# A change to a kernel

A Trainium2 kernel in raw Bass. Each change is traced through the code before it is run; then its result is given, and at the end why.

## The inputs

From the reference program:

~~~python
kernel_name = 'mk_gnn_preln_d1_gnn_r16_673c24'
~~~

The reference program's inputs, by name, type and shape:

~~~text
x: float32 [1024, 512]
src: int32 [16384]
dst: int32 [16384]
L0_gnn_cond: float32 [16, 256, 512]
L0_gnn_bn_w: float32 [512]
L0_gnn_bn_b: float32 [512]
L0_gnn_gcn_in_w: float32 [512, 512]
L0_gnn_gcn_in_b: float32 [512]
L0_gnn_gcn_out_w: float32 [512, 512]
L0_gnn_gcn_out_b: float32 [512]
L0_gnn_Wq: float32 [4, 512, 512]
L0_gnn_Wk: float32 [4, 512, 512]
L0_gnn_Wv: float32 [4, 512, 512]
L0_gnn_Wo: float32 [4, 512, 512]
L0_gnn_ln2_w: float32 [4, 512]
L0_gnn_ln2_b: float32 [4, 512]
L0_gnn_ln3_w: float32 [4, 512]
L0_gnn_ln3_b: float32 [4, 512]
L0_gnn_geglu_w: float32 [4, 512, 4096]
L0_gnn_geglu_b: float32 [4, 4096]
L0_gnn_ffo_w: float32 [4, 2048, 512]
L0_gnn_ffo_b: float32 [4, 512]
~~~

## The kernel

This version passes the check below. Parts that the changes do not touch are left out, as marked.

~~~python
import concourse.bass as bass
from concourse import mybir
from contextlib import ExitStack
def gnn_preln_kernel(
    nc: bass.Bass,
    x: bass.AP,
    src: bass.AP,
    dst: bass.AP,
    condT: bass.AP,
    pieces: bass.AP,
    cols: bass.AP,
    rows: bass.AP,
    out: bass.AP,
):
# ... lines 15 to 22 left out
    P = 128
    N, D = x.shape
    NT, KC = N // P, D // P
# ... lines 26 to 28 left out
    E = src.shape[0] * src.shape[1]
    CHUNKS = E // P
    HALF = N // 2
# ... lines 32 to 35 left out
    FIRST_PIECES = 10
    COL = {"bn_w": 0, "bn_b": 4, "ln2_w": 8, "ln2_b": 24, "ln3_w": 40, "ln3_b": 56, "geglu_b": 72}
    EPS = 1e-5
    FLUSHES = 3
# ... lines 40 to 47 stand in the diff
    Q_SCALE = 0.125
    assert NT == GROUPS and L * 32 == 128 and FLUSH * FLUSHES == CHUNKS + NT - 1 and CHUNKS == P
    assert MID_LOW == MID_HIGH
    assert P * SHIFT * MINUS == -(MID_LOW + DIGIT * MID_HIGH) and FLUSH * P + 1 <= 2 * MID_LOW + 1
    assert (FLUSH * P + 1) * DIGIT - DIGIT * MID_HIGH - MID_LOW < 2.0 ** 24 and MID_LOW + DIGIT * MID_HIGH < 2.0 ** 24
    with ExitStack() as ctx:
        def sb(name, shape, dt, where=ctx):
            return where.enter_context(nc.sbuf_tensor(name, shape, dt))
        def sem(name):
            return ctx.enter_context(nc.semaphore(name))
# ... lines 58 to 76 left out
        x_stats = sb("x_stats", [P, NT, 6], f32)
        x_mv = sb("x_mv", [P, NT, 2], f32)
# ... lines 79 to 98 left out
        (h,), (oh_s, oh_d, iota0, iota1, shift, minus, before, ones16, ind, ge, per_col, need_row), (_, raw0) = overlay(
            [("h", [P, NT, D], f32)],
            [("oh_s", [P, RING, P], f16), ("oh_d", [P, RING, HALF], f16), ("iota0", [P, SLOTS + 1], f16),
             ("iota1", [P, HALF], f16), ("shift", [P, HALF], f16), ("minus", [P, P], f16),
# ... lines 103 to 105 left out
        (w_hi,), (_, dig_h, xs_a) = overlay(
            [("w_hi", [P, 4, KC, D], f32r)],
            [("over_wq_hi", [P, KC, D], f32), ("dig_h", [P, NT, HALF], f32), ("xs_a", [P, NT // 2, D], f32)])
        (w_lo,), (_, dig_l, xs_b) = overlay(
            [("w_lo", [P, 4, KC, D], f32r)],
            [("over_wq_lo", [P, KC, D], f32), ("dig_l", [P, NT, HALF], f32), ("xs_b", [P, NT // 2, D], f32)])
        (at_hi,), cond, xT3 = overlay(
            [("at_hi", [P, NT, N], f32r)],
            [(f"cond{s}_{part}", [P, KC, 2 * M], f32r) for s in range(2) for part in ("hi", "lo")],
            [(f"xT3{s}_{part}", [P, KC, HALF], f32r) for s in range(2) for part in ("hi", "lo")])
# ... lines 116 to 122 left out
        (x0T,), (oh_s2, oh_d2), (at16,), (xs_2,), (kT_hi, kT_lo, pT), (wf_hi, wf_lo) = overlay(
            [("x0T", [P, KC, N], f32)],
            [("oh_s2", [P, RING, P], f16), ("oh_d2", [P, RING, HALF], f16)],
# ... lines 126 to 130 left out
        (d_low, d_high), (xs_hi,), (at16b,), (pe_, pn, q_sb, z2, xT2_hi, xT2_lo), (f0_hi, f0_lo) = overlay(
            [("d_low", [P, CHUNKS, 32], f16), ("d_high", [P, 32, CHUNKS], f16)],
# ... lines 133 to 141 left out
        (ends_i, low_i, pay, d5, chunk, lane, srt, bank_i), (qbd_hi, qbd_lo), (gel, ff) = overlay(
            [("ends_i", [P, 2, CHUNKS], i32), ("low_i", [P, CHUNKS], i32), ("pay", [P, 2, CHUNKS], f32),
             ("d5", [P, 2, CHUNKS], f16), ("chunk", [P, CHUNKS], f32),
             ("lane", [P, CHUNKS], f32), ("srt", [P, 4, SLOTS], f32), ("bank_i", [P, SLOTS], i32)],
# ... lines 146 to 151 left out
        strip = ind[:, :, :].rearrange("p b n -> p (b n)")[:, 0:HALF + 3 * P]
        one_of = [ind[:, 3, :], ind[:, 7, :]]
        upto = dig_l[:, 0, :].bitcast(f16).rearrange("p (b n) -> p b n", n=P)
        d5_i = dig_l[:, 1, 0:2 * CHUNKS].bitcast(i32).rearrange("p (a n) -> p a n", a=2)
        blk_i = dig_l[:, 2, 0:CHUNKS].bitcast(i32)
# ... lines 157 to 176 left out
        def low_of(t):
            return dig_l[:, t, 0:HALF // 2].bitcast(i16)
        def low_sum(t):
            return counts[:, t, 0:HALF // 2].bitcast(i16)
# ... lines 181 to 187 left out
        pos, chunk_up = ps[:, 7, 0:CHUNKS], ps[:, 7, CHUNKS:2 * CHUNKS]
# ... lines 189 to 197 left out
        ends_ok, ind_ok, d5_ok, pay_ok = sem("ends_ok"), sem("ind_ok"), sem("d5_ok"), sem("pay_ok")
        col_mm, col_ok, upto_ok, n_mm, need_ok = (sem("col_mm"), sem("col_ok"), sem("upto_ok"), sem("n_mm"),
                                                  sem("need_ok"))
        strip_ok, a_acc = sem("strip_ok"), sem("a_acc")
        start_mm, start_ok, rank_mm, pos_ok = sem("start_mm"), sem("start_ok"), sem("rank_mm"), sem("pos_ok")
        code_ok, square_ok = sem("code_ok"), sem("square_ok")
        ge_ok, ge_mm, bank_ok, srt_ok = sem("ge_ok"), sem("ge_mm"), sem("bank_ok"), sem("srt_ok")
        d_apart_ok, d_oh_ok, b_ln, b_rs = sem("d_apart_ok"), sem("d_oh_ok"), sem("b_ln"), sem("b_rs")
# ... lines 206 to 212 stand in the diff
        a_digit, a_low, a_dec = sem("a_digit"), sem("a_low"), sem("a_dec")
        xs_lo_odd, agg_half = sem("xs_lo_odd"), sem("agg_half")
        deg_mm, deg_ok, dinv_ok = sem("deg_mm"), sem("deg_ok"), sem("dinv_ok")
        g_mm, xs_ok, xs_hi_ok, xs_lo_ok, agg_mm, gcn_ok = (
            sem("g_mm"), sem("xs_ok"), sem("xs_hi_ok"), sem("xs_lo_ok"), sem("agg_mm"), sem("gcn_ok"))
        hT_mm = sem("hT_mm")
        w_hi_ok, w_ok = sem("w_hi_ok"), sem("w_ok")
# ... lines 220 to 244 left out
        def attn_place(part, which, half):
            return (w_hi, w_lo)[part][:, which, 2 * half:2 * half + 2, :].rearrange("p k n -> p (k n)")
        def up_place(part, a, r):
            return (wg_hi, wg_lo)[part][:, a, 2 * r:2 * r + 2].rearrange("p k v n -> p (k v n)")
        def mlp_place(part, j, a, s):
            if s == 0:
                return (wf_hi, wf_lo)[part][:, a].rearrange("p c n -> p (c n)")
            if s == 3 or (isinstance(j, int) and 2 * j + a == MG - 1):
                return attn_place(part, j, a)
            return up_place(part, 1 - a, s - 1)
        @block.sync
        def _(sp):
            sp.dma_start(ends_i[:, 0, :], src).then_inc(ends_in, 16)
            sp.dma_start(ends_i[:, 1, :], dst).then_inc(ends_in, 16)
            for half in range(2):
                r = slice(half * NT // 2, (half + 1) * NT // 2)
                sp.dma_start(x1[:, r, :], x.rearrange("(t p) d -> p t d", p=P)[:, r, :]).then_inc(x_in[half], 16)
            sp.dma_start(cols_sb[:, :], cols).then_inc(cols_in, 16)
            sp.dma_start(bias_row[:, :], rows[0:1, :].partition_broadcast(P)).then_inc(row_in, 16)
            def piece(n, slot, first=False):
                if not first:
                    sp.wait_ge(w_ok, n - 1)
# ... lines 267 to 273 left out
            sp.wait_ge(oh_used, CHUNKS + FLUSH * FLUSHES)
# ... lines 275 to 282 left out
            sp.wait_ge(w_ok, FIRST_PIECES)
# ... lines 284 to 290 left out
            with sp.Fori(0, L) as l:
# ... lines 292 to 295 left out
                with sp.Fori(0, MG // 2) as j:
                    for a in range(2):
                        for r in range(4):
                            n = FIRST_PIECES + PIECES * l + 8 * j + 4 * a + r
                            sp.wait_ge(w_ok, n - 1)
# ... lines 301 to 303 left out
                sp.wait_ge(w_ok, FIRST_PIECES + PIECES * l + PIECES)
# ... lines 305 to 309 left out
            sp.wait_ge(w_ok, FIRST_PIECES + PIECES * L)
            for half, buf in enumerate((xs_a, xs_b)):
                r = slice(half * NT // 2, (half + 1) * NT // 2)
                sp.dma_start(buf[:, :, :], x.rearrange("(t p) d -> p t d", p=P)[:, r, :])\
                  .then_inc(res_in[half], 16)
            for t in range(NT):
                sp.wait_ge(res_ok, t + 1)
# ... lines 317 to 321 left out
        def _(pool):
# ... lines 323 to 330 left out
            pool.iota(iota0[:, :], pattern=[[1, SLOTS + 1]], base=0, channel_multiplier=0,
# ... lines 332 to 334 left out
            pool.iota(iota1[:, :], pattern=[[1, HALF]], base=1, channel_multiplier=0,
# ... lines 336 to 339 left out
                wait_apart(pool, ln, 2 * k + 2)
                pool.tensor_scalar(veps[:, :], mv[:, 1:2], EPS, None, ALU.add).then_inc(rs, 1)
                pool.wait_ge(rs, 2 * k + 1)
                pool.tensor_tensor(rstd[:, :], veps[:, :], mhalf[:, 0:1], ALU.pow).then_inc(rs, 1)
# ... lines 344 to 357 stand in the diff
                pool.tensor_scalar(x_veps[:, part], x_mv[:, part, 1], EPS, None, ALU.add).then_inc(x_rs, 1)
                pool.wait_ge(x_rs, 4 * half + 1)
                pool.tensor_tensor(x_rstd[:, part], x_veps[:, part], mhalf[:, part], ALU.pow).then_inc(x_rs, 1)
                pool.wait_ge(x_rs, 4 * half + 2)
# ... lines 362 to 367 stand in the diff
            pool.tensor_tensor(x_veps[:, KC:2 * KC], x_veps[:, 0:KC], mhalf[:, 0:KC], ALU.pow).then_inc(b_rs, 1)
            pool.wait_ge(deg_ok, 1)
            pool.tensor_tensor(dinv[:, :], deg[:, :], mhalf[:, :], ALU.pow).then_inc(dinv_ok, 1)
# ... lines 371 to 373 left out
            def xs_split(use, step):
                for t in range(0, NT, step):
                    pool.wait_ge(xs_hi_ok, NT * use + t + 1)
                    pool.tensor_tensor(xs_lo[:, t, :], xs_of(use, t), bits(xs_hi[:, t, :]), ALU.subtract)\
# ... lines 378 to 381 left out
            with pool.Fori(0, L) as l:
                norm0 = 2 * NT * l
                def x2_low(g):
                    pool.wait_ge(x2_hi_ok, GROUPS * l + g + 1)
                    pool.tensor_tensor(xT2_lo[:, :, :].rearrange("p k n -> p (k n)"), full[:, 0, :],
                                       bits(xT2_hi[:, :, :].rearrange("p k n -> p (k n)")),
                                       ALU.subtract).then_inc(x2_ok, 1)
# ... lines 389 to 394 left out
                def x3_low(t):
                    r = slice(t % 4 * P, (t % 4 + 1) * P)
                    pool.wait_ge(x3_hi_ok, NT * l + t + 1)
                    for ks in (slice(0, 2), slice(2, KC)):
                        last = pool.tensor_tensor(xT3_lo[t // 4][:, ks, r],
                                                  full[:, t % 2, :].rearrange("p (k n) -> p k n", n=P)[:, ks, :],
                                                  bits(xT3_hi[t // 4][:, ks, r]), ALU.subtract)
                    last.then_inc(x3_ok, 1)
                def f_low(j, a, s):
                    half, c = s // 2, s % 2
                    pool.wait_ge(f_hi_ok, 32 * l + 8 * j + 4 * a + s + 1)
                    pool.tensor_tensor(f_lo[a][:, c, half * HALF:(half + 1) * HALF], ff[:, s % 2, :],
                                       bits(f_hi[a][:, c, half * HALF:(half + 1) * HALF]),
                                       ALU.subtract).then_inc(f_ok, 1)
                def weights_low(j, a, s):
                    w_low(FIRST_PIECES + PIECES * l + 8 * j + 4 * a + 2 + s, s % 2,
# ... lines 411 to 437 left out
            for t in range(NT):
                pool.wait_ge(y_hi, KC + t + 1)
                pool.tensor_tensor(yT_lo[:, :, t * P:(t + 1) * P],
                                   full[:, t % 2, :].rearrange("p (k n) -> p k n", n=P),
                                   bits(yT_hi[:, :, t * P:(t + 1) * P]), ALU.subtract).then_inc(y_lo, 1)
            xs_split(1, 2)
        @block.scalar
        def _(act):
            def w_high(n, slot, place):
                wait_apart(act, stage_in[slot], 8 * n + (16 if slot == 0 else 8))
                act.activation(place, stage[:, slot, :], ACT.Copy).then_inc(w_hi_ok, 1)
            def cond_high(n, slot, part, raw):
                act.activation(cond_hi[slot][:, 2 * part:2 * part + 2, :].rearrange("p k n -> p (k n)"), raw[:, part, :],
                               ACT.Copy).then_inc(c_hi, 1)
            act.wait_ge(col_mm, 1)
            act.activation(per_col[:, :], ps[:, 0, 0:NT], ACT.Copy).then_inc(col_ok, 1)
            act.activation(deg[:, :], ps[:, 0, 0:NT], ACT.Copy).then_inc(col_ok, 1)
# ... lines 455 to 460 left out
            act.activation(need[0:NT, :], ps[0:NT, 1, 0:1], ACT.Copy, scale=1.0 / P, bias=(P - 1) / 2 / P)\
                .then_inc(need_ok, 1)
            act.wait_ge(need_ok, 1)
            act.activation(need[0:NT, :], need[0:NT, :], ACT.Copy, bias=ROUND).then_inc(need_ok, 1)
# ... lines 465 to 474 stand in the diff
                               bias=x_nm[:, t:t + 1]).then_inc(x0_ok, 1)
            def x0T_of(t):
                act.wait_ge(x0_mm, t + 1)
                act.activation(x0T[:, :, t * P:(t + 1) * P],
                               ps[:, 4 + t % 4, :].rearrange("p (k n) -> p k n", n=P), ACT.Relu)\
                    .then_inc(x0T_ok, 1)
            def y_high(k):
                act.wait_ge(bn_ok, 3)
                act.activation(yT_hi[:, k, :], x0T[:, k, :], ACT.Identity, scale=bn[:, k:k + 1],
                               bias=bn[:, KC + k:KC + k + 1]).then_inc(y_hi, 1)
            def y_by_scalar(k):
                act.activation(y_place(k), x0T[:, k, :], ACT.Identity, scale=bn[:, k:k + 1],
                               bias=bn[:, KC + k:KC + k + 1]).then_inc(y_far, 1)
            def xs_high(use, t):
                act.wait_ge(xs_ok, NT * use + t + 1)
                act.activation(xs_hi[:, t, :], xs_of(use, t), ACT.Copy).then_inc(xs_hi_ok, 1)
            def xs_of_g(t):
                act.wait_ge(g_mm, t + 1)
                act.activation(xs_of(0, t), ps[:, 4 + t % 4, :], ACT.Identity, scale=dinv[:, t:t + 1])\
                    .then_inc(xs_ok, 1)
                xs_high(0, t)
            def sign(c):
                if c >= RING:
                    act.wait_ge(oh_used, c - RING + 1)
# ... lines 499 to 525 stand in the diff
                    if f == 2:
                        act.wait_ge(a_acc, 2 * t + 2)
                    act.activation(place[t], ps[:, t, :], ACT.Copy, bias=ROUND, scale=1 / DIGIT).then_inc(a_digit, 1)
                def high(t):
                    act.wait_ge(a_dec, t + 1)
                    act.activation(at_hi[:, t, :], at16[:, t, :], ACT.Copy, bias=FLUSHES * MID_LOW)\
                        .then_inc(a_hi, 1)
                act.wait_ge(oh_used, CHUNKS + FLUSH * (f + 1))
# ... lines 534 to 540 left out
            def code_square(j):
                if j >= 2 * RING:
                    act.wait_ge(oh_used, CHUNKS + j - 2 * RING + 1)
                act.activation(ring_of(j)[0][:, j % RING, :], iota0[:, 0:P], ACT.Square, bias=minus_of[:, j:j + 1])\
                    .then_inc(square_ok, 1)
            def code_weigh(j):
                place = ring_of(j)[0][:, j % RING, :]
                act.wait_ge(square_ok, codes_by_scalar(j))
                act.activation(place, place, ACT.Relu, scale=-DIGIT, bias=srt[:, 2, j:j + 1])\
                    .then_inc(code_ok, 1)
            act.wait_ge(srt_ok, 9)
            for f in range(FLUSHES):
                coded = [j for j in range(FLUSH * f, FLUSH * (f + 1)) if coded_by_scalar(j)]
                code_square(coded[0])
                for j, ahead in zip(coded, coded[1:]):
                    code_square(ahead)
                    code_weigh(j)
                    if f == 1 and j == coded[len(coded) // 2]:
                        for n in range(2, 4):
                            w_high(n, n % 2, attn_place(0, 0, n % 2))
# ... lines 561 to 563 left out
            for n in range(4, FIRST_PIECES):
                w_high(n, n % 2, attn_place(0, (n - 2) // 2, n % 2))
# ... lines 566 to 571 left out
            with act.Fori(0, L) as l:
                def raw_here(n):
                    wait_apart(act, raw_in, 16 * GROUPS * l + 16 * n + 16)
                def v_high(u, mc, slot, bank=V_BANK):
                    act.wait_ge(v_mm, u + 1)
                    act.activation(v_hi[:, slot, mc, :], ps[:, bank, :], ACT.Copy).then_inc(v_hi_ok, 1)
                def k_high(u):
                    act.wait_ge(k_mm, u + 1)
                    act.activation(kT_hi[:, :], ps[:, K_BANK, :], ACT.Copy).then_inc(k_hi_ok, 1)
                def x2_high(g):
                    act.wait_ge(full2_ok, g + 1)
                    act.activation(xT2_hi[:, :, :].rearrange("p k n -> p (k n)"), full[:, 0, :], ACT.Copy)\
                        .then_inc(x2_hi_ok, 1)
                def q_copy(g):
                    act.wait_ge(q_mm, g + 1)
                    act.activation(q_sb[:, :], ps[:, Y_BANK, :], ACT.Copy, scale=Q_SCALE).then_inc(q_ok, 1)
                def q_high(g):
                    act.wait_ge(qt_mm, g + 1)
                    for e in range(2):
                        r = slice(64 * e, 64 * e + 64)
                        last = act.activation(
                            qbd_hi[r, :, :, r],
                            ps[r, X_BANK, :].rearrange("d (p b n) -> d p b n", p=PAIRS, b=2), ACT.Copy)
                    last.then_inc(qb_hi_ok, 1)
                def o_high(g):
                    act.wait_ge(o_part_ok, 2 + PAIRS * g + PAIRS)
                    act.activation(oT_hi[:, :, :], o_full[:, :, :], ACT.Copy).then_inc(o_hi_ok, 1)
                def x3_high(t):
                    act.wait_ge(t3_mm, NT * l + t + 1)
                    wait_apart(act, x3_ok, NT * l + t + 1)
                    for k in range(KC):
                        last = act.activation(full[:, t % 2, k * P:(k + 1) * P],
                                              ps[:, T3_BANK[t], k * P:(k + 1) * P], ACT.Identity,
                                              scale=cols_sb[:, bass.ds(COL["ln3_w"] + KC * l + k, 1)],
                                              bias=cols_sb[:, bass.ds(COL["ln3_b"] + KC * l + k, 1)])
                    last.then_inc(full3_ok, 1)
                    act.wait_ge(full3_ok, NT * l + t + 1)
                    act.activation(xT3_hi[t // 4][:, :, t % 4 * P:(t % 4 + 1) * P],
                                   full[:, t % 2, :].rearrange("p (k n) -> p k n", n=P), ACT.Copy)\
                        .then_inc(x3_hi_ok, 1)
                def up_high(r):
                    w_high(FIRST_PIECES + PIECES * l + r, r, up_place(0, 0, r))
                def unit(u, g, p, par, last=False, first=False, opens_last=False):
                    if first:
# ... lines 616 to 618 left out
                    for b in range(2):
                        e = act.activation(pe_[:, b, :], ps[:, S_BANK, b * M:(b + 1) * M], ACT.Exp,
                                           bias=nmx[:, b:b + 1], accum_out=rsum[:, b:b + 1])
                    e.then_inc(exp_ok, 1)
                    if not (first or last and p == 3):
# ... lines 624 to 632 left out
                    if p == 0 and not first:
# ... lines 634 to 641 left out
                    act.activation(pT[:, :, 0, :], ps[:, T_BANK, :].rearrange("p (c n) -> p c n", n=P),
                                   ACT.Copy)\
# ... lines 644 to 683 left out
                def gelu(j, a, s, weights=True):
                    b = COL["geglu_b"] + 32 * l + 16 + 4 * j + 2 * a + s % 2
                    wait_apart(act, u_mm, 32 * l + 8 * j + 4 * a + s + 1)
                    act.activation(gel[:, s % 2, :], ps[:, step_bank(j, a, s, 1), :], ACT.Gelu,
                                   bias=cols_sb[:, bass.ds(b, 1)]).then_inc(gel_ok, 1)
                    if weights:
                        w_high(FIRST_PIECES + PIECES * l + 8 * j + 4 * a + 2 + s, s % 2, mlp_place(0, j, a, s))
                def f_high(j, a, s):
                    half, c = s // 2, s % 2
                    act.wait_ge(ff_ok, 32 * l + 8 * j + 4 * a + s + 1)
                    act.activation(f_hi[a][:, c, half * HALF:(half + 1) * HALF], ff[:, s % 2, :], ACT.Copy)\
# ... lines 695 to 717 left out
            act.wait_ge(w_ok, FIRST_PIECES + PIECES * L)
            act.wait_ge(c_lo, 2 * GROUPS * L + 2)
            for t in range(NT):
                act.wait_ge(bnf_ok, 2 + t + 1)
                act.activation(yT_hi[:, :, t * P:(t + 1) * P],
                               full[:, t % 2, :].rearrange("p (k n) -> p k n", n=P), ACT.Copy)\
                    .then_inc(y_hi, 1)
            act.wait_ge(at_in, 16)
            for t in range(NT):
                act.activation(at_hi[:, t, :], at16b[:, t, :], ACT.Copy, bias=FLUSHES * MID_LOW)\
# ... lines 728 to 733 left out
            for t in range(NT):
                act.wait_ge(res_in[t // (NT // 2)], 16)
                act.activation(z_end(t), x_end(t), ACT.Identity, scale=x_rstd[:, t:t + 1], bias=x_nm[:, t:t + 1])\
                    .then_inc(x_end_ok, 1)
        @block.vector
        def _(dve):
            dve.sem_inc(o_part_ok, 2)
            dve.sem_inc(h_att, 1)
            def norm_stats(k, parts):
                for n, part in enumerate(parts):
                    st = dve.bn_stats(stats[:, n, :], part)
                st.then_inc(ln, 1)
                wait_apart(dve, ln, 2 * k + 1)
                dve.bn_aggr(mv[:, :], stats[:, 0:len(parts), :].rearrange("p a s -> p (a s)"))\
# ... lines 748 to 762 left out
            for b in range(NT):
                last = dve.tensor_scalar(ind[:, b, :], blk_i, float(b), None, ALU.is_equal)
            last.then_inc(ind_ok, 1)
            dve.wait_ge(ends_ok, 4)
            dve.tensor_copy(d5[:, :, :], d5_i).then_inc(d5_ok, 1)
            dve.tensor_scalar(pay_half[:, :, 1], ends_i[:, 1, :], 1.0, -0.5, ALU.add, ALU.mult).then_inc(pay_ok, 1)
            dve.tensor_scalar(pay_half[:, :, 0], low_i[:, :], -0.5, None, ALU.mult).then_inc(pay_ok, 1)
            dve.tensor_scalar(lane_of, iota1[:, 0:P], P + 0.5, None, ALU.subtract).then_inc(pay_ok, 1)
            def x_stats_of(half):
                tiles = range(half * NT // 2, (half + 1) * NT // 2)
                dve.wait_ge(x_in[half], 16)
                if half:
                    dve.wait_ge(x_ln, NT)
                for t in tiles:
                    dve.bn_stats(x_stats[:, t, :], x1[:, t, :]).then_inc(x_ln, 1)
                dve.wait_ge(x_ln, NT * half + NT // 2)
                for t in tiles:
                    dve.bn_aggr(x_mv[:, t, :], x_stats[:, t, :]).then_inc(x_ln, 1)
            x_stats_of(0)
            dve.wait_ge(start_mm, 1)
            dve.tensor_scalar(start_c[:, :], ps[:, 1, NT:2 * NT], float(P), (P - 1) / 2, ALU.mult, ALU.subtract)\
# ... lines 784 to 790 left out
            last.then_inc(pos_ok, 1)
            dve.wait_ge(pos_ok, 1)
            dve.tensor_reduce(pos, pos_in.rearrange("p b c -> p c b"), AX.X, ALU.add).then_inc(pos_ok, 1)
            dve.wait_ge(pos_ok, 2)
            dve.tensor_scalar(chunk_up, pos, 1.0 / P, ROUND, ALU.mult, ALU.add).then_inc(pos_ok, 1)
            dve.wait_ge(pos_ok, 3)
            dve.tensor_scalar(chunk[:, :], chunk_up, ROUND, 0.5, ALU.subtract, ALU.add).then_inc(pos_ok, 1)
            dve.wait_ge(pos_ok, 4)
            dve.scalar_tensor_tensor(lane[:, :], chunk[:, :], -float(P), pos, ALU.mult, ALU.add).then_inc(pos_ok, 1)
            def strips():
                dve.memset(strip[:, 0:3 * P], 0.0).then_inc(strip_ok, 1)
                dve.tensor_scalar(strip[:, 3 * P:], iota1[:, :], index[:, 0:1], None, ALU.is_equal).then_inc(strip_ok, 1)
                dve.tensor_scalar(one_of[1], iota1[:, 0:P], index[:, 0:1], DIGIT, ALU.is_equal, ALU.mult)\
                    .then_inc(strip_ok, 1)
            def z1_by_vector(t):
# ... lines 806 to 821 stand in the diff
                sc, sh = bn[:, 0:KC], bn[:, KC:2 * KC]
                dve.tensor_tensor(sc, x_veps[:, KC:2 * KC], cols_sb[:, COL["bn_w"]:COL["bn_w"] + KC], ALU.mult)\
                    .then_inc(bn_ok, 1)
                dve.wait_ge(bn_ok, 1)
                dve.tensor_tensor(sh, x_mv[:, 0:KC, 0], sc, ALU.mult).then_inc(bn_ok, 1)
                dve.wait_ge(bn_ok, 2)
                dve.tensor_tensor(sh, cols_sb[:, COL["bn_b"]:COL["bn_b"] + KC], sh, ALU.subtract).then_inc(bn_ok, 1)
            def scatter(c):
                if c >= RING:
                    dve.wait_ge(oh_used, c - RING + 1)
                dve.tensor_scalar(oh_d[:, c % RING, 2 * P:4 * P].bitcast(f32), lane_of, lane[:, c:c + 1],
                                  pay_word[:, c:c + 1], ALU.is_equal, ALU.mult).then_inc(oh_ok, 1)
            def cond_low(n, slot, part, raw):
                wait_apart(dve, c_hi, 2 * n + part + 1)
                place = slice(2 * part, 2 * part + 2)
                dve.tensor_tensor(cond_lo[slot][:, place, :].rearrange("p k n -> p (k n)"), raw[:, part, :],
                                  bits(cond_hi[slot][:, place, :].rearrange("p k n -> p (k n)")), ALU.subtract)\
                    .then_inc(c_lo, 1)
            def xs_low(t):
                dve.wait_ge(xs_hi_ok, t + 1)
                dve.tensor_tensor(xs_lo[:, t, :], xs_of(0, t), bits(xs_hi[:, t, :]), ALU.subtract).then_inc(xs_lo_ok, 1)
            def first_w_low(n):
                dve.wait_ge(w_hi_ok, n + 1)
# ... lines 845 to 855 stand in the diff
                    .then_inc(bnf_ok, 1)
            def y_low(k):
                if k < 2:
                    dve.wait_ge(bnf_ok, k + 1)
                else:
# ... lines 861 to 893 stand in the diff
                    last.then_inc(deg_ok, 1)
                if c == 40:
                    strips()
                    dve.tensor_scalar(ge[0:NT, :], iota0[0:NT, 0:SLOTS], first_c[0:NT, 0:1], None, ALU.is_ge)\
                        .then_inc(ge_ok, 1)
                if c == 64:
# ... lines 900 to 907 stand in the diff
            dve.tensor_copy(to, ps[:, 0, 0:SLOTS]).then_inc(srt_ok, 1)
            dve.tensor_copy(of, ps[:, 1, 0:SLOTS]).then_inc(srt_ok, 1)
            dve.wait_ge(srt_ok, 2)
            dve.tensor_tensor(to_1, ps[:, 0, 1:SLOTS + 1], to, ALU.subtract).then_inc(srt_ok, 1)
            dve.tensor_tensor(of, ps[:, 1, 1:SLOTS + 1], of, ALU.subtract).then_inc(srt_ok, 1)
            dve.wait_ge(srt_ok, 4)
            dve.tensor_scalar(upper, to_1, HALF + 1.0, None, ALU.is_ge).then_inc(srt_ok, 1)
            dve.tensor_scalar(w, to_1, 1.0, None, ALU.is_ge).then_inc(srt_ok, 1)
            dve.wait_ge(srt_ok, 6)
            dve.scalar_tensor_tensor(to, upper, -float(HALF), to_1, ALU.mult, ALU.add).then_inc(srt_ok, 1)
# ... lines 918 to 920 left out
            def one_hots(j):
                n, slot = CHUNKS + j, j % RING
# ... lines 923 to 925 left out
                if not coded_by_scalar(j):
                    dve.tensor_scalar(s_place[:, slot, :], iota0[:, 0:P], of[:, j:j + 1], w[:, j:j + 1],
                                      ALU.is_equal, ALU.mult)
                dve.tensor_scalar(d_place[:, slot, :], iota1[:, :], to[:, j:j + 1], None, ALU.is_equal)\
                    .then_inc(oh_ok, 1)
            def take_low(f, t):
                dve.wait_ge(a_digit, NT * f + t + 1)
                if f == 0:
                    dve.scalar_tensor_tensor(low_sum(t), digit(counts[:, t, HALF:N]), -DIGIT, ps[:, t, :],
# ... lines 935 to 938 left out
            def add_middle(t):
                low, high = low_sum(t), counts[:, t, HALF:N]
# ... lines 941 to 943 left out
            def at_low(t, use=0):
                dve.wait_ge(a_hi, NT * use + t + 1)
                dve.scalar_tensor_tensor(at_lo[:, t, :], (at16, at16b)[use][:, t, :], FLUSHES * MID_LOW,
                                         bits(at_hi[:, t, :]), ALU.add, ALU.subtract).then_inc(a_lo, 1)
            def add_last(t):
                low, high = slice(0, HALF), slice(HALF, N)
                dve.wait_ge(a_acc, 2 * t + 2)
                dve.tensor_tensor(at16[:, t, high], digit(dig_h[:, t, :]), counts[:, t, high], ALU.add)
                dve.wait_ge(a_low, NT * FLUSHES - NT + t + 1)
# ... lines 953 to 958 stand in the diff
                    for t in range(NT):
                        take_low(j // FLUSH - 1, t)
                    if j // FLUSH == 2:
# ... lines 962 to 980 left out
            for n in range(4, FIRST_PIECES):
                first_w_low(n)
# ... lines 983 to 985 left out
            def gcn(use):
                if use:
                    for half in range(2):
                        for t in range(half * NT // 2, (half + 1) * NT // 2):
# ... lines 990 to 992 left out
                        for t in range(half * NT // 2 + 1, (half + 1) * NT // 2, 2):
                            dve.wait_ge(xs_hi_ok, NT * use + t + 1)
                            dve.tensor_tensor(xs_lo[:, t, :], xs_of(use, t), bits(xs_hi[:, t, :]), ALU.subtract)\
# ... lines 996 to 1000 left out
                for t in range(NT):
# ... lines 1002 to 1007 left out
                    if use:
                        dve.wait_ge(gcn_ok, NT + t + 1)
                        dve.wait_ge(x1_ok, t + 1)
                        dve.tensor_tensor(h[:, t, :], h[:, t, :], z_end(t), ALU.add).then_inc(res_ok, 1)
            def z2_of(g, k, place=z2):
                norm_wait(k)
                dve.tensor_scalar(place[:, :], h[:, g, :], mv[:, 0:1], rstd[:, 0:1],
                                  ALU.subtract, ALU.mult).then_inc(z2_ok, 1)
# ... lines 1016 to 1018 left out
            with dve.Fori(0, L) as l:
                norm0 = 2 * NT * l
                def v_low(u, mc, slot, bank=V_BANK):
                    dve.wait_ge(v_hi_ok, u + 1)
                    dve.tensor_tensor(v_lo[:, slot, mc, :], ps[:, bank, :], bits(v_hi[:, slot, mc, :]),
                                      ALU.subtract).then_inc(v_ok, 1)
                def k_low(u):
                    dve.wait_ge(k_hi_ok, u + 1)
                    dve.tensor_tensor(kT_lo[:, :], ps[:, K_BANK, :], bits(kT_hi[:, :]), ALU.subtract)\
# ... lines 1028 to 1036 left out
                def q_low(g):
                    dve.wait_ge(qb_hi_ok, g + 1)
                    for e in range(2):
                        r = slice(64 * e, 64 * e + 64)
                        last = dve.tensor_tensor(
                            qbd_lo[r, :, :, r], ps[r, X_BANK, :].rearrange("d (p b n) -> d p b n", p=PAIRS, b=2),
                            bits(qbd_hi[r, :, :, r]), ALU.subtract)
# ... lines 1044 to 1052 left out
                def o_low(g):
                    dve.wait_ge(o_hi_ok, g + 1)
                    dve.tensor_tensor(oT_lo[:, :, :], o_full[:, :, :], bits(oT_hi[:, :, :]), ALU.subtract)\
# ... lines 1056 to 1067 left out
                def unit(u, g, p, par, last=False, first=False, t=0):
                    ln2 = p == 0 and not (isinstance(t, int) and t == GROUPS - 1)
                    ln3 = p == 1 and not (isinstance(t, int) and t == 0)
                    if first:
                        k_low(u + 1)
                    softmax(u)
                    if not (first or last and p == 3):
                        k_low(u + 1)
                    if ln2:
                        norm_stats(norm0 + (1 if first else 2 * t), [h[:, t + 1, :]])
# ... lines 1078 to 1112 left out
                def z3_of(g, k):
                    norm_wait(k)
                    dve.tensor_scalar(z3[:, g, :], h[:, g, :], mv[:, 0:1], rstd[:, 0:1],
                                      ALU.subtract, ALU.mult).then_inc(z3_ok, 1)
# ... lines 1117 to 1121 left out
                def up_low(r):
                    n = FIRST_PIECES + PIECES * l + r
                    wait_apart(dve, w_hi_ok, n + 1)
                    dve.tensor_tensor(up_place(1, 0, r), stage[:, r, :], bits(up_place(0, 0, r)), ALU.subtract)\
                        .then_inc(w_ok, 1)
                def x2_low(g):
                    dve.wait_ge(x2_hi_ok, g + 1)
                    dve.tensor_tensor(xT2_lo[:, :, :].rearrange("p k n -> p (k n)"), full[:, 0, :],
                                      bits(xT2_hi[:, :, :].rearrange("p k n -> p (k n)")),
                                      ALU.subtract).then_inc(x2_ok, 1)
                def x3_low(t):
# ... lines 1133 to 1135 left out
                    dve.tensor_tensor(xT3_lo[t // 4][:, :, r], full[:, t % 2, :].rearrange("p (k n) -> p k n", n=P),
                                      bits(xT3_hi[t // 4][:, :, r]), ALU.subtract).then_inc(x3_ok, 1)
# ... lines 1138 to 1161 left out
                unit(UNITS * l, GROUPS * l, 0, 0, first=True)
# ... lines 1163 to 1221 left out
        def _(pe):
            def product(bank, steps, first=True, last=True):
                n = len(steps)
                for i, (l_hi, l_lo, r_hi, r_lo) in enumerate(steps):
                    pe.matmul(bank, l_hi, r_hi, start=(first and i == 0), stop=False)
                    pe.matmul(bank, l_hi, r_lo, start=False, stop=False)
                    end = pe.matmul(bank, l_lo, r_hi, start=False, stop=(last and i == n - 1))
                return end
# ... lines 1230 to 1234 left out
            def x_transpose(t):
                if t < 4:
                    pe.wait_ge(x0_ok, t + 1)
                else:
                    pe.wait_ge(x0_far, t - 3)
                    pe.wait_ge(x0T_ok, t - 3)
                for k in range(KC):
                    last = pe.transpose(ps[:, 4 + t % 4, k * P:(k + 1) * P], z1[:, t, k * P:(k + 1) * P], ident[:, :])
                last.then_inc(x0_mm, 1)
# ... lines 1244 to 1247 left out
            for half in range(2):
                part = slice(4 * half, 4 * half + 4)
                pe.matmul(ps[:, 2 + half, :], before[:, :], ind[:, part, :].rearrange("p b n -> p (b n)"),
                          start=True, stop=False)
                last = pe.matmul(ps[:, 2 + half, :], ones16[:, :], upto[:, part, :].rearrange("p b n -> p (b n)"),
# ... lines 1253 to 1255 left out
            pe.matmul(ps[:, 1, NT:2 * NT], need_row[0:NT, :], before[0:NT, 0:NT], start=True, stop=True)
            pe.matmul(ps[0:NT, 1, 2 * NT:2 * NT + 1], before[0:NT, 0:NT], need_row[0:NT, 0:1], start=True, stop=True)\
                .then_inc(start_mm, 1)
            def g_product(t, bank):
# ... lines 1260 to 1265 stand in the diff
                codes = halves(oh_d[:, c % RING, 2 * P:4 * P])
                for a in range(2):
# ... lines 1268 to 1285 stand in the diff
                        .then_inc(ge_mm, 1)
                if c in range(G_FIRST, G_FIRST + G_STEP * NT, G_STEP):
                    t = (c - G_FIRST) // G_STEP
                    if t == 0:
                        pe.wait_ge(y_lo, KC)
                        pe.wait_ge(w_ok, 2)
                        pe.wait_ge(x0T_ok, NT)
# ... lines 1293 to 1295 left out
            def open_sums(f):
                for t in range(NT):
# ... lines 1298 to 1300 left out
                    if f == 0:
                        at = 3 * P - t % 4 * P
                        pe.matmul(ps[:, t, :], one_of[t // 4], strip[:, at:at + HALF], start=False, stop=True)
# ... lines 1304 to 1309 left out
            for j in range(FLUSH * FLUSHES):
                if j % FLUSH == 0:
                    open_sums(j // FLUSH)
                if j % RING == 0:
                    _, at = nc.values_load_multi_w_load_instructions(
                        bank_i[0:1, j:j + RING], engines=[mybir.EngineType.PE], min_val=0, max_val=N // P * HALF - HALF,
                        skip_runtime_bounds_check_because="a count of blocks, 1 to 8, times 512 less 512")
                n, slot = CHUNKS + j, j % RING
# ... lines 1318 to 1321 left out
                pe.matmul(sums[:, bass.ds(at[j % RING], HALF)], s_place[:, slot, :], d_place[:, slot, :],
                          start=False, stop=False, skip_group_check=True).then_inc(oh_used, 1)
            def aggregate(use):
                def one(s, t):
                    r = slice(t * P, (t + 1) * P)
                    return product(ps[:, t, :], [(at_hi[:, s, r], at_lo[:, s, r], xs_hi[:, s, :], xs_lo[:, s, :])],
                                   first=(s == 0), last=(s == NT - 1))
# ... lines 1329 to 1356 left out
            with pe.Fori(0, L) as l:
# ... lines 1358 to 1402 left out
                def t2(g, place=z2):
                    pe.wait_ge(z2_ok, g + 1)
                    for k in range(KC):
                        last = pe.transpose(ps[:, X_BANK, k * P:(k + 1) * P], place[:, k * P:(k + 1) * P], ident[:, :])
# ... lines 1407 to 1430 left out
                def mlp_product(j, a, s, v, r=slice(0, HALF)):
                    half, c = s // 2, s % 2
# ... lines 1433 to 1439 left out
                def unit(u, g, p, par, last=False, first=False, opens_last=False, group0=False):
# ... lines 1441 to 1448 left out
                    if p == 3 and last:
                        pe.wait_ge(w_ok, FIRST_PIECES + PIECES * l + 2)
# ... lines 1451 to 1489 left out
                pe.wait_ge(w_ok, PIECES * l + FIRST_PIECES)
# ... lines 1491 to 1510 left out
                def mlp_up(j, a):
                    pe.wait_ge(w_ok, FIRST_PIECES + PIECES * l + 8 * j + 4 * a + 1)
                    for s in range(4):
                        mlp_step(j, a, s)
                def mlp_down(j, a, first=False):
                    pe.wait_ge(w_ok, FIRST_PIECES + PIECES * l + 8 * j + 4 * a + 3)
# ... lines 1517 to 1526 left out
                mlp_product(0, 0, 0, 1, slice(2 * P, HALF)).then_inc(u_mm, 1)
# ... lines 1528 to 1538 left out
                mlp_product(0, 0, 2, 1, slice(2 * P, HALF)).then_inc(u_mm, 1)
# ... lines 1540 to 1553 left out
            pe.wait_ge(w_ok, FIRST_PIECES + PIECES * L)
# ... lines 1555 to 1562 left out
    P, L = 128, a["Wq"].shape[0]
# ... lines 1564 to 1595 left out
~~~

## The check

Each version is built for the chip and then run in the instruction-level simulator with its race detector on. The run must end, and the outputs must be finite and agree with the reference within bounds. A version can fail by a data race, a semaphore race, a deadlock, NaN or inf, wrong values, a read of memory that it has not written, or a refusal by the build. The simulator fills memory that was never written with NaN and refuses most reads of bytes that still belong to an earlier tile. The race detector takes semaphore waits and drains, with what follows from them, as order. Queue order serves between TensorE's matmuls and transposes, except in the row-tile case below; on another engine it does not order a compute instruction's write after an earlier compute instruction's read, whatever the distance. It also counts as data races, when nothing orders them, two engines on one PSUM bank and 32-partition quadrant, reads included; two matmuls from different row tiles of one tiling mode into one bank and quadrant; and two Pool instructions in which different Q7 cores both read or both write the same 16 partitions, the cores being counted from each operand's start partition. A wait on an engine's compute instruction covers its earlier compute instructions. Most reads of SBUF or PSUM bytes last written under another tensor's name are refused, padding included.

## Change 1, to the kernel above

~~~diff
--- before.py
+++ after.py
@@ -40,8 +40,7 @@
     FLUSH = (CHUNKS + NT - 1) // FLUSHES
     SLOTS = CHUNKS + NT
     RING = 8
-    HIGH_BY_POOL = 12
-    G_FIRST, G_STEP = 23, 12
+    G_FIRST, G_STEP = 15, 14
     DIGIT, MID_LOW, MID_HIGH = 5776.0, 2880.0, 2880.0
     SHIFT, MINUS = 545.0, -238.5
     ROUND = 1.5 * 2.0 ** 23
@@ -206,7 +205,7 @@
         ln = sem("ln")
         rs = sem("rs")
         x_ln, x_rs, x1_ok, x_end_ok = sem("x_ln"), sem("x_rs"), sem("x1_ok"), sem("x_end_ok")
-        x0_ok, x0_far, d_rest_ok, res_ok, x0_mm, x0T_ok = sem("x0_ok"), sem("x0_far"), sem("d_rest_ok"), sem("res_ok"), sem("x0_mm"), sem("x0T_ok")
+        x0_ok, x0_far, res_ok, x0_mm, x0T_ok = sem("x0_ok"), sem("x0_far"), sem("res_ok"), sem("x0_mm"), sem("x0T_ok")
         bn_ok, bnf_ok, y_far, y_hi, y_lo = sem("bn_ok"), sem("y_far"), sem("bnf_ok"), sem("y_hi"), sem("y_lo")
         c_hi, c_lo = sem("c_hi"), sem("c_lo")
         oh_ok, sign_ok, oh_used, a_hi, a_lo = sem("oh_ok"), sem("sign_ok"), sem("oh_used"), sem("a_hi"), sem("a_lo")
@@ -344,14 +343,11 @@
             def w_low(n, slot, hi, lo):
                 pool.wait_ge(w_hi_ok, n + 1)
                 pool.tensor_tensor(lo, stage[:, slot, :], bits(hi), ALU.subtract).then_inc(w_ok, 1)
-            def d_apart(which, out, n):
-                pool.tensor_tensor(out, d5[:, which, :].unsqueeze(2).broadcast_to([P, CHUNKS, n]),
-                                   iota0[:, 0:n].unsqueeze(1).broadcast_to([P, CHUNKS, n]),
-                                   ALU.subtract).then_inc(d_apart_ok, 1)
             pool.wait_ge(d5_ok, 1)
             pool.wait_ge(iota_ok, 1)
-            d_apart(0, d_low[:, :, :], 32)
-            d_apart(1, d_high[:, 0:HIGH_BY_POOL, :].rearrange("p v c -> p c v"), HIGH_BY_POOL)
+            pool.tensor_tensor(d_low[:, :, :], d5[:, 0, :].unsqueeze(2).broadcast_to([P, CHUNKS, 32]),
+                               iota0[:, 0:32].unsqueeze(1).broadcast_to([P, CHUNKS, 32]),
+                               ALU.is_equal).then_inc(d_oh_ok, 1)
             for half in range(2):
                 part = slice(half * NT // 2, (half + 1) * NT // 2)
                 pool.wait_ge(x_ln, NT * half + NT)
@@ -362,6 +358,8 @@
                 pool.tensor_tensor(x_nm[:, part], x_mv[:, part, 0], x_rstd[:, part], ALU.mult).then_inc(x_rs, 1)
                 pool.wait_ge(x_rs, 4 * half + 3)
                 pool.tensor_scalar(x_nm[:, part], x_nm[:, part], -1.0, None, ALU.mult).then_inc(x_rs, 1)
+                if half == 0:
+                    w_low(0, 0, attn_place(1, 0, 0), attn_place(0, 0, 0))
             pool.wait_ge(b_ln, 2 * KC)
             pool.tensor_scalar(x_veps[:, 0:KC], x_mv[:, 0:KC, 1], EPS, None, ALU.add).then_inc(b_rs, 1)
             pool.wait_ge(b_rs, 1)
@@ -465,10 +463,12 @@
             act.wait_ge(need_ok, 2)
             act.activation(need_row[0:NT, :], need[0:NT, 0:1].broadcast_to([NT, P]), ACT.Copy, bias=-ROUND)\
                 .then_inc(need_ok, 1)
+            def d_apart(first, end):
+                for v in range(first, end):
+                    last = act.activation(d_high[:, v, :], d5[:, 1, :], ACT.Copy, bias=-float(v))
+                last.then_inc(d_apart_ok, 1)
             act.wait_ge(d5_ok, 1)
-            for v in range(HIGH_BY_POOL, 32):
-                last = act.activation(d_high[:, v, :], d5[:, 1, :], ACT.Copy, bias=-float(v))
-            last.then_inc(d_rest_ok, 1)
+            d_apart(0, 20)
             def z1_of(t):
                 act.wait_ge(x_rs, 4)
                 act.activation(z1[:, t, :], x1[:, t, :], ACT.Identity, scale=x_rstd[:, t:t + 1],
@@ -499,27 +499,32 @@
                 act.activation(oh_d[:, c % RING, 0:SLOTS + 1], iota0[:, :], ACT.Sign, scale=-1.0,
                                bias=chunk[:, c:c + 1])\
                     .then_inc(sign_ok, 1)
+            def signs(first, end):
+                for c in range(first, end):
+                    sign(c)
+            for n in range(2):
+                w_high(n, n, attn_place(0, 0, n))
+            for t in range(4):
+                z1_of(t)
             act.wait_ge(iota_ok, 1)
             act.wait_ge(pos_ok, 4)
-            for c in range(CHUNKS):
-                sign(c)
-                if c == 3:
-                    for t in range(4):
-                        z1_of(t)
-                if 7 <= c < 15:
-                    x0T_of(c - 7)
-                if c in (10, 16):
-                    w_high(c // 16, c // 16, attn_place(0, 0, c // 16))
-                if c == 18:
-                    for k in range(KC):
-                        if k >= 2:
-                            y_by_scalar(k)
-                        y_high(k)
-                if c in range(G_FIRST + 8, G_FIRST + 8 + G_STEP * NT, G_STEP):
-                    t = (c - G_FIRST - 8) // G_STEP
-                    if t == 0:
-                        act.wait_ge(dinv_ok, 1)
-                    xs_of_g(t)
+            signs(0, 8)
+            for t in range(4):
+                x0T_of(t)
+            d_apart(20, 32)
+            for t in range(4, NT):
+                x0T_of(t)
+            signs(8, G_FIRST + 1)
+            for k in range(KC):
+                if k >= 2:
+                    y_by_scalar(k)
+                y_high(k)
+            for t in range(NT):
+                first = G_FIRST + 1 + G_STEP * t
+                signs(first, min(first + G_STEP, CHUNKS))
+                if t == 0:
+                    act.wait_ge(dinv_ok, 1)
+                xs_of_g(t)
             def a_digits(f):
                 place = [counts[:, t, HALF:N] if f == 0 else dig_h[:, t, :] for t in range(NT)]
                 def cut_at(t):
@@ -806,16 +811,16 @@
                 dve.wait_ge(x_rs, 8)
                 dve.tensor_scalar(z1[:, t, :], x1[:, t, :], x_rstd[:, t:t + 1], x_nm[:, t:t + 1], ALU.mult, ALU.add)\
                     .then_inc(x0_far, 1)
-            def batch_stats():
-                dve.wait_ge(x0T_ok, NT)
+            def batch_stats(half):
+                dve.wait_ge(x0T_ok, NT // 2 * (half + 1))
                 for k in range(KC):
-                    for half in range(2):
-                        last = dve.bn_stats(x_stats[:, 2 * k + half, :], x0T[:, k, half * HALF:(half + 1) * HALF])
-                    last.then_inc(b_ln, 1)
-                dve.wait_ge(b_ln, KC)
-                for k in range(KC):
-                    dve.bn_aggr(x_mv[:, k, :], x_stats[:, 2 * k:2 * k + 2, :].rearrange("p a s -> p (a s)"))\
-                        .then_inc(b_ln, 1)
+                    last = dve.bn_stats(x_stats[:, 2 * k + half, :], x0T[:, k, half * HALF:(half + 1) * HALF])
+                last.then_inc(b_ln, KC // 2)
+                if half:
+                    dve.wait_ge(b_ln, KC)
+                    for k in range(KC):
+                        dve.bn_aggr(x_mv[:, k, :], x_stats[:, 2 * k:2 * k + 2, :].rearrange("p a s -> p (a s)"))\
+                            .then_inc(b_ln, 1)
             def batch_scale():
                 dve.wait_ge(b_rs, 2)
                 dve.wait_ge(cols_in, 16)
@@ -845,11 +850,9 @@
                 which = max(n - 2, 0) // 2
                 dve.tensor_tensor(attn_place(1, which, n % 2), stage[:, n % 2, :], bits(attn_place(0, which, n % 2)),
                                   ALU.subtract).then_inc(w_ok, 1)
-            def d_equal(place, n):
-                dve.wait_ge(d_apart_ok, n)
-                if n == 2:
-                    dve.wait_ge(d_rest_ok, 1)
-                dve.tensor_scalar(place, place, 0.0, None, ALU.is_equal).then_inc(d_oh_ok, 1)
+            def high_equal():
+                dve.wait_ge(d_apart_ok, 2)
+                dve.tensor_scalar(d_high[:, :, :], d_high[:, :, :], 0.0, None, ALU.is_equal).then_inc(d_oh_ok, 1)
             def y_of(k):
                 dve.wait_ge(bn_ok, 3)
                 dve.tensor_scalar(y_place(k), x0T[:, k, :], bn[:, k:k + 1], bn[:, KC + k:KC + k + 1], ALU.mult, ALU.add)\
@@ -861,33 +864,30 @@
                     dve.wait_ge(y_far, k - 1)
                 dve.wait_ge(y_hi, k + 1)
                 dve.tensor_tensor(yT_lo[:, k, :], y_place(k), bits(yT_hi[:, k, :]), ALU.subtract).then_inc(y_lo, 1)
+            def scatters(first, end):
+                for c in range(first, end):
+                    scatter(c)
+            x_stats_of(1)
             dve.wait_ge(pay_ok, 3)
             dve.wait_ge(pos_ok, 5)
-            for c in range(CHUNKS):
+            scatters(0, 8)
+            for t in range(4, NT):
+                z1_by_vector(t)
+            batch_stats(0)
+            scatters(8, 11)
+            batch_stats(1)
+            dve.wait_ge(w_ok, 1)
+            first_w_low(1)
+            high_equal()
+            scatters(11, G_FIRST + 1)
+            batch_scale()
+            for k in range(2):
+                y_of(k)
+            for k in range(KC):
+                y_low(k)
+            for c in range(G_FIRST + 1, CHUNKS):
                 scatter(c)
-                if c == 1:
-                    x_stats_of(1)
-                if c == 8:
-                    for t in range(4, NT):
-                        z1_by_vector(t)
-                if c == 11:
-                    d_equal(d_low[:, :, :], 1)
-                if c == 13:
-                    first_w_low(0)
-                if c == 14:
-                    batch_stats()
-                if c == 16:
-                    d_equal(d_high[:, :, :], 2)
-                if c == 18:
-                    batch_scale()
-                    y_of(0)
-                    y_of(1)
-                    y_low(0)
-                if c == 19:
-                    first_w_low(1)
-                if 20 <= c < 23:
-                    y_low(c - 19)
-                if c == 26:
+                if c == G_FIRST + 6:
                     dve.wait_ge(deg_mm, 1)
                     for q in range(4):
                         last = dve.tensor_scalar(deg[32 * q:32 * q + 32, :], ps[0:32, 2, q:32:4], 1.0, None, ALU.add)
@@ -900,8 +900,8 @@
                     dve.wait_ge(ge_mm, 1)
                     dve.tensor_scalar(bank_i[0:1, :], ps[0:1, 3, 0:SLOTS], float(HALF), -float(HALF),
                                       ALU.mult, ALU.add).then_inc(bank_ok, 1)
-                if c in range(G_FIRST + 13, G_FIRST + 13 + G_STEP * NT, G_STEP):
-                    xs_low((c - G_FIRST - 13) // G_STEP)
+                if c in range(G_FIRST + G_STEP + 4, CHUNKS, G_STEP):
+                    xs_low((c - G_FIRST - G_STEP - 4) // G_STEP)
             to, of, w, upper = (srt[:, n, :] for n in range(4))
             to_1 = pay[:, :, :].rearrange("p a c -> p (a c)")[:, 0:SLOTS]
             dve.wait_ge(oh_used, CHUNKS)
@@ -953,6 +953,8 @@
                 dve.tensor_tensor(at16[:, t, low], low_of(t), low_sum(t), ALU.add).then_inc(a_dec, 1)
             for j in range(FLUSH * FLUSHES):
                 one_hots(j)
+                if j == 1:
+                    xs_low(NT - 1)
                 if j in (80, 83):
                     first_w_low(2 + (j - 80) // 3)
                 if j >= FLUSH and j % FLUSH == 2 * RING - 1:
@@ -1260,6 +1262,10 @@
                 r = slice(t * P, (t + 1) * P)
                 product(ps[:, bank, :], [(yT_hi[:, k, r], yT_lo[:, k, r], w_hi[:, 0, k, :], w_lo[:, 0, k, :])
                                          for k in range(KC)]).then_inc(g_mm, 1)
+            for t in range(4):
+                if t == 3:
+                    pe.wait_ge(pos_ok, 5)
+                x_transpose(t)
             for c in range(CHUNKS):
                 pe.wait_ge(sign_ok, c + 1)
                 pe.wait_ge(oh_ok, c + 1)
@@ -1268,18 +1274,15 @@
                     last = pe.matmul(ps[:, a, 0:SLOTS + 1], codes[:, :, 1 - a], oh_d[:, c % RING, 0:SLOTS + 1],
                                      start=(c == 0), stop=(c == CHUNKS - 1))
                 last.then_inc(oh_used, 1)
-                if 4 <= c < 8:
-                    x_transpose(c - 4)
-                if 9 <= c < 13:
-                    x_transpose(c - 5)
-                if 18 <= c < 22:
-                    if c == 18:
-                        pe.wait_ge(d_oh_ok, 2)
-                    for e in range(32 * (c - 18), 32 * (c - 17)):
+                if c == 7:
+                    for t in range(4, NT):
+                        x_transpose(t)
+                if c == G_FIRST:
+                    pe.wait_ge(d_oh_ok, 2)
+                    for e in range(CHUNKS):
                         last = pe.matmul(ps[0:32, 2, 0:32], d_low[:, e, :], d_high[:, :, e], start=(e == 0),
                                          stop=(e == CHUNKS - 1))
-                    if c == 21:
-                        last.then_inc(deg_mm, 1)
+                    last.then_inc(deg_mm, 1)
                 if c == 48:
                     pe.wait_ge(ge_ok, 1)
                     pe.matmul(ps[0:1, 3, 0:SLOTS], ones16[0:NT, 0:1], ge[0:NT, :], start=True, stop=True)\
~~~

### Trace

1. Hunks in order.
 - Constants: `HIGH_BY_POOL` goes; `G_FIRST, G_STEP` becomes 15, 14.
 - Semaphores: `d_rest_ok` goes.
 - Pool: `d_low` is made by one `is_equal`, incrementing `d_oh_ok`; Pool no longer writes `d_high`; `w_low(0, 0, ...)` is added after half 0 of the `x_rs` chain.
 - ACT: `d_apart(first, end)` writes all 32 rows of `d_high`; the sign loop is rescheduled, with `w_high(0)`, `w_high(1)` and `z1_of(0..3)` ahead of `pos_ok`.
 - DVE: `batch_stats(half)` touches `x_stats`, `b_ln`; `high_equal` replaces `d_equal`; the scatter loop is rescheduled; `xs_low(NT-1)` moves to j == 1.
 - PE: transposes 0..3 precede the loop (banks 4..7), 4..7 come at c == 7, and all 128 degree matmuls (bank 2) at c == 15.

2. G steps. `range(15, 15 + 14*8, 14)` gives c = 15, 29, ..., 113, eight products. ACT reads g(t) after signs up to 29+14t; for t = 7 `first` = 114 and the end is min(128, 128), so all 128 signs are issued. DVE `range(33, 128, 14)` gives 33, 47, 61, 75, 89, 103, 117: seven calls, t = 0..6, and j == 1 supplies t = 7. `xs_lo_ok` still receives eight increments.

3. Degree one-hots. Does `d_oh_ok` reach 2 only when both are complete? Pool adds 1 and `high_equal` adds 1, with no others. `pe.wait_ge(d_oh_ok, 2)` needs both. `high_equal` waits `d_apart_ok` 2, which ACT's two groups supply: rows 0..19, then 20..31. Every row is written before the in-place compare. Comparing f16 `d5` with `iota0` 0..31 gives the same 1/0 as subtract then compare. Pool operands lie in SBUF at the same partitions, so each core stays in its own 16. The Trainium skill does not list which ALU comparisons Pool takes in a tensor_tensor; some risk remains.

4. Weight pieces. ACT now runs `w_high(0)` and `w_high(1)` early, waiting only on `stage_in`. Pool's `w_low(0)` waits `w_hi_ok` 1 and raises `w_ok` to 1. DVE has `dve.wait_ge(w_ok, 1)` before `first_w_low(1)`, so the two producers of `w_ok` are ordered and SP's wait for `n - 1` has one meaning. The destination `w_lo[:, 0, 0:2]` lies under `over_wq_lo`, while `upto`, `d5_i` and `blk_i` lie in `dig_l`, after it. The same holds for `w_hi[:, 0]` against `dig_h`. Could Pool stall? ACT reaches `w_high(0)` without `x_rs`, so there is no cycle.

5. Batch statistics. `batch_stats(0)` waits `x0T_ok` 4, so columns 0..511 are present; it writes `x_stats` 0, 2, 4, 6. Those slots were read by earlier `bn_aggr` on DVE, and queue order does not order a write after a read there. `z1_by_vector` waits `x_rs` 8, raised by Pool after `x_ln` 16, which the last `bn_aggr` raises. That closes it. Pool's reads of `x_mv` also precede `x_rs` 8. `b_ln` gets 2 and 2, the wait is 4, then four aggregates make 8 = `2 * KC`. The Trainium skill says compute semaphores increment by 1; an engine-attached increment of 2 is a possible refusal. The printed `dve.sem_inc(o_part_ok, 2)` is a stand-alone increment and does not settle it.

6. Transposes. ACT raises `x0_ok` 1..4 after `x_rs` 4. PE transposes 0..2 into banks 4..6 and, before t == 3, waits `pos_ok` 5. Bank 7 holds `pos` and `chunk_up`, whose last reader is the `lane` instruction, the fifth increment. Closed. At c == 7 transposes 4..7 need `x0_far` 1..4, which DVE gives after `scatters(0, 8)`, and `x0T_ok` 1..4, which ACT gives after `signs(0, 8)`. Neither waits for PE beyond c = 7.
 `ident` has no printed wait. If Pool or DVE writes it early, `x_rs` 4 covers it through `x0_ok`; its writer is left out.
 `z1_of` now writes before `pos_ok`. Whether `z1` shares bytes with `pos_in` stands in lines left out.

7. First ring turns. ACT: signs 0..7, x0T 0..3, d_apart, x0T 4..7, signs 8..15; sign 8 waits `oh_used` 1 and sign 15 waits 8. DVE: scatters 0..7, z1 4..7, stats half 0, scatters 8..10, stats half 1, weight low, `high_equal`, scatters 11..15. PE at c = 8 needs sign 8, which waits for nothing of PE later than its c = 7 transposes. PE passes c = 15 with `sign_ok` 16 and `oh_ok` 16, all issued by then.

8. At c = 15 PE runs the degree matmuls, raises `deg_mm`, then waits `y_lo` 4, `w_ok` 2, `x0T_ok` 8. `y_lo` needs `batch_scale`, which needs `b_rs` 2, then `b_ln` 8: all independent of PE past c = 7. `y_low(2)`, `y_low(3)` wait `y_far` 1, 2, and ACT supplies them. `deg` is written at DVE c == 21; scatter 21 waits `oh_used` 14. Pool's `dinv` then follows, and ACT waits for it after sign 29, which itself waits `oh_used` 22. PE can reach 22 since signs and scatters continue. No cycle.
 The overlay puts `xs_hi` over `d_low`/`d_high`; its first write follows `dinv_ok`, `deg_ok`, `deg_mm`, so PE has read them.

9. Middle and last trips. At c = 71 product 4 reuses bank 4, drained by ACT after sign 29. `xs_low(1)` at c = 47 needs ACT past sign 43, which needs `oh_used` 36. `ge` at 40, PE at 48 and DVE at 64 keep their order. For t = 7, ACT's sign 127 waits `oh_used` 120 and product 7 is at c = 113, so both finish. `xs_low(7)` at j == 1 waits `xs_hi_ok` 8, which depends on nothing DVE produces later.

10. One order did change. ACT's read of bank 7 in `xs_of_g(7)` used to precede signs 116..127 (trip 115), so PE's last `sign_ok` wait covered it. It now follows sign 127, and `open_sums(0)` writes banks 4..7 again. Whether PE waits there for `xs_ok` stands in lines 1298 to 1300 and 1304 to 1309, left out. The printed lines neither open nor close it.

11. Does moving `xs_low(7)` past the `srt_ok` increments endanger `xs_of(0, 7)`? ACT's codes start once `srt_ok` is 9 and may run beside it. The place behind `xs_of` is left out. `counts` is written only after `oh_used` 128 + FLUSH, which follows DVE's j == 1.

12. Weighing. No printed line gives a certain fault; counts match and no cycle appears. The riskiest printed access is the transpose into bank 7, closed by `pe.wait_ge(pos_ok, 5)`. The remaining risk is a data race at banks 4..7 in `open_sums(0)`, then the place of `z1`, then a refusal of the increment of 2 or of Pool's `is_equal`. A pass is forecast.

Verdict before the run: it passes the check (chance of passing: 64 in 100).

### Result

The version was refused by the build.

~~~text
AssertionError: tensor_tensor on nc.gpsimd: is_equal with in0 dt.float16, in1 dt.float16 and out dt.float16 has no Pool-engine datapath: with a floating-point out the Pool engine runs only pow, or add, subtract and mult on floating-point inputs (neuron-cc: NCC_IBIR766 "the Pool engine only supports pow/add/subtract/mult for float TensorTensor", or NCC_IXCG966 / NCC_IXCG083 when in0 is a 32- or 64-bit integer); use nc.vector.tensor_tensor
  line 1596, in kernel: gnn_preln_kernel(nc, *args)
  line 320, in gnn_preln_kernel: @block.gpsimd
  line 348, in _: pool.tensor_tensor(d_low[:, :, :], d5[:, 0, :].unsqueeze(2).broadcast_to([P, CHUNKS, 32]),
~~~

## Trying a fix

Step 3 left this open and step 12 named it: the refused instruction is Pool's `tensor_tensor` into `d_low` with `ALU.is_equal`, all three operands float16. Pool can subtract there, and the comparison with zero can go to DVE, after a wait covering Pool's write. No other printed Pool instruction compares.

~~~diff
--- before.py
+++ after.py
@@ -348,5 +348,5 @@
             pool.tensor_tensor(d_low[:, :, :], d5[:, 0, :].unsqueeze(2).broadcast_to([P, CHUNKS, 32]),
                                iota0[:, 0:32].unsqueeze(1).broadcast_to([P, CHUNKS, 32]),
-                               ALU.is_equal).then_inc(d_oh_ok, 1)
+                               ALU.subtract).then_inc(d_apart_ok, 1)
             for half in range(2):
                 part = slice(half * NT // 2, (half + 1) * NT // 2)
@@ -852,5 +852,6 @@
                                   ALU.subtract).then_inc(w_ok, 1)
             def high_equal():
-                dve.wait_ge(d_apart_ok, 2)
+                dve.wait_ge(d_apart_ok, 3)
+                dve.tensor_scalar(d_low[:, :, :], d_low[:, :, :], 0.0, None, ALU.is_equal).then_inc(d_oh_ok, 1)
                 dve.tensor_scalar(d_high[:, :, :], d_high[:, :, :], 0.0, None, ALU.is_equal).then_inc(d_oh_ok, 1)
             def y_of(k):
~~~

`d_apart_ok` receives one increment from Pool and two from ACT, so a wait for 3 covers every writer of `d_low` and `d_high`. DVE's two comparisons give the `d_oh_ok` 2 that PE awaits. Pool's subtract waits for nothing PE does after c = 7, so no cycle arises. The refusal came before the DVE and PE blocks were built: the increment of `KC // 2` on `b_ln` and the order of bank 7 in `open_sums(0)` remain untested. A pass is somewhat likelier than not. Chance of passing: 66 in 100.

The patched version read memory that it had not written, or went out of bounds.

~~~text
RuntimeError: Attempt to read data for sbuf tensor w_lo (id: 55) accessed memory that's uninitialized
~~~

### A second try, on top of the first

The refused Pool comparison is gone; a second fault that it hid shows. The message names a read of `w_lo` before any write. Pool's helper is `w_low(n, slot, hi, lo)`: it reads `bits(hi)` and writes `lo`. The change's call passes `attn_place(1, 0, 0)` as `hi` and `attn_place(0, 0, 0)` as `lo`. `attn_place` picks `(w_hi, w_lo)[part]`, so Pool reads unwritten `w_lo[:, 0, 0:2]` and would overwrite the high part in `w_hi`. The repair swaps the two arguments, as `first_w_low` has them; step 4 took the destination as right. Separately, step 10 left the order at bank 7 open: the change moved ACT's last product read behind sign 127. A wait for `xs_ok` at `NT` before `open_sums` orders it on printed lines.

~~~diff
--- before.py
+++ after.py
@@ -360,5 +360,5 @@
                 pool.tensor_scalar(x_nm[:, part], x_nm[:, part], -1.0, None, ALU.mult).then_inc(x_rs, 1)
                 if half == 0:
-                    w_low(0, 0, attn_place(1, 0, 0), attn_place(0, 0, 0))
+                    w_low(0, 0, attn_place(0, 0, 0), attn_place(1, 0, 0))
             pool.wait_ge(b_ln, 2 * KC)
             pool.tensor_scalar(x_veps[:, 0:KC], x_mv[:, 0:KC, 1], EPS, None, ALU.add).then_inc(b_rs, 1)
@@ -1314,4 +1314,5 @@
             for j in range(FLUSH * FLUSHES):
                 if j % FLUSH == 0:
+                    pe.wait_ge(xs_ok, NT)
                     open_sums(j // FLUSH)
                 if j % RING == 0:
~~~

Pool now reads the half of `w_hi` that ACT's `w_high(0)` wrote before `w_hi_ok` 1, and writes `w_lo[:, 0, 0:2]`, which PE reads after `w_ok` 2. No count changes. ACT raises `xs_ok` to 8 from PE's product at c = 113 and signs that need only earlier ring slots, so the new wait closes no cycle. The place of `z1` and other left-out lines stay as risks, since the run stopped early. A pass is likelier than not. Chance of passing: 77 in 100.

The patched version passed the check.

The run confirms the subtract with DVE's comparison and the swapped arguments, both cures for the check; the patched version was not run on a chip. `pe.wait_ge(xs_ok, NT)` was guessed at left-out lines, no run tested it alone, and for f = 1 and 2 it orders nothing new. Given up are Pool's comparison and an overlap: the one on `d_low` now also waits for ACT's rows of `d_high`.

## Why change 1 failed

The deciding rule comes from the build's message: with a floating-point output, Pool's `tensor_tensor` has only pow, add, subtract and mult. Before the change, Pool's `d_apart` only subtracted, and `d_equal` compared on the vector engine.

The second rule comes from the check: most reads of bytes that nothing has written are refused, and this Pool `tensor_tensor`'s read of `w_lo` was. Before the change both low parts of the first weight pieces came from `first_w_low`, which writes `attn_place(1, ...)` and reads `attn_place(0, ...)`.

On a chip. The build refuses this version, so no program exists and nothing reaches a chip.

The trace in hindsight. Step 3 reached the right line but left its legality open as "some risk remains", and step 12 ranked it last, behind races in unseen lines. The diff itself spoke against it: the removed Pool code only subtracted, the removed `is_equal` ran on the vector engine, and every other printed Pool `tensor_tensor` uses subtract, mult or pow.

Step 4 called `w_lo[:, 0, 0:2]` the destination, while the printed call made `w_hi[:, 0, 0:2]` the output. It checked which bytes overlap but not which argument was the output, and so missed the second fault. Step 12's "No printed line gives a certain fault" is therefore false: the call and the helper's parameters are both printed.

The increment `KC // 2` and the place of `z1` stand in the patched version, and the check raised nothing there. Step 10's question about banks 4 to 7 is not answered: the patched version adds a wait at that place, so its run does not show whether the left-out lines already held one.

To carry over. When a change gives a Pool `tensor_tensor` a new operation or new dtypes, check the operation and the dtypes against what Pool supports before tracing any order. For a helper called in a new place, match each argument to its parameter to find which one is the output.
